# A change to a kernel

A Trainium2 kernel in raw Bass. Each change is traced through the code before it is run; then its result is given, and at the end why.

## The inputs

The reference program's inputs, by name, type and shape:

~~~text
x: float32 [12500, 48]
src: int32 [200000]
dst: int32 [200000]
edge_attr_32: float32 [200000, 32]
edge_attr_48: float32 [200000, 48]
L0_gnn_W1: float32 [128, 128]
L0_gnn_b1: float32 [128]
L0_gnn_W2: float32 [128, 48]
L0_gnn_b2: float32 [48]
L1_gnn_eps: float32 [1]
~~~

## The kernel

This version passes the check below.

~~~python
from contextlib import ExitStack
import concourse.bass as bass
from concourse import mybir
F32 = mybir.dt.float32
I32 = mybir.dt.int32
U32 = mybir.dt.uint32
ALU = mybir.AluOpType
ACT = mybir.ActivationFunctionType
AX = mybir.AxisListType
N = 12500
D = 48
DE = 32
H = 128
E = 200000
P = 128
TILES = 4
GE = P * TILES
UNROLL = 4
WIN = 48
GROUPS = -(-E // (GE * UNROLL)) * UNROLL
ITERS = GROUPS // UNROLL
EPAD = GROUPS * GE
HALVES = GROUPS // 2
GP = GROUPS // 4
BLK = 100
NP = N // BLK
CHUNKS = 10
CB = BLK // CHUNKS
NBANKS = 4
ACCW = P * ITERS
XROWS = N + 1
TROWS = -(-(XROWS + P) // P) * P
NORM_EPS = 1e-5
assert NP * BLK == N and ACCW >= N and GP <= P and CB * D <= GE and WIN + D + DE == P
assert 4 * GE + GROUPS * TILES + TROWS // P * D <= ACCW
def build(nc, x, xT, src_tiles, dst_tiles, dst_groups, e32, e48, w1, w2, b1, b2, eps, ident, iota, center,
          earlier, spare, out):
    ctx = ExitStack()
    with ctx:
        def sb(name, shape, dt=F32):
            return ctx.enter_context(nc.sbuf_tensor(name, shape, dt))
        def pb(name, shape, dt=F32):
            return ctx.enter_context(nc.psum_tensor(name, shape, dt))
        def sem(name):
            return ctx.enter_context(nc.semaphore(name))
        def sems(name, n):
            return [sem(f"{name}{k}") for k in range(n)]
        x1_dram = nc.dram_tensor("x1_dram", (N, D), F32, kind="Internal").ap()
        table = [nc.dram_tensor(f"table{n}_dram", (TROWS, D), F32, kind="Internal").ap() for n in range(2)]
        ident_sb = sb("ident_sb", [P, P])
        iota_sb = sb("iota_sb", [P, WIN])
        center_sb = sb("center_sb", [D, D])
        w1_dst = sb("w1_dst", [D, H])
        w2_sb = sb("w2_sb", [H, D])
        b1_sb = sb("b1_sb", [H, 1])
        b2_sb = sb("b2_sb", [P, D])
        res_scale = sb("res_scale", [P, 1])
        norm_eps = sb("norm_eps", [P, 1])
        zeros = sb("zeros", [D, P])
        ones = sb("ones", [GP, P])
        low = sb("low", [GP, 4])
        high = sb("high", [GP, 4])
        base = sb("base", [GP, 4])
        wide = sb("wide", [GP, 4])
        spread = sb("spread", [GP, GP, 4])
        base_row = sb("base_row", [1, GROUPS], I32)
        n_wide = sb("n_wide", [1, 1])
        n_wide_i = sb("n_wide_i", [1, 1], I32)
        rel = sb("rel", [P, GROUPS + 1, TILES])
        idx = sb("idx", [P, UNROLL, TILES], U32)
        edge = sb("edge", [P, UNROLL, TILES, P])
        e48_sb = sb("e48_sb", [P, UNROLL, TILES, D])
        x_win = sb("x_win", [D, UNROLL, WIN])
        w_edge = sb("w_edge", [P, UNROLL, H])
        edgeT = sb("edgeT", [P, 2, GE])
        hT = sb("hT", [H, 2, GE])
        pre1 = sb("pre1", [P, 2, TILES, D])
        msg = sb("msg", [P, 2, TILES, D])
        acc = [sb("acc0", [D, ACCW]), sb("acc1", [P, ACCW])]
        dst_g = acc[1][0:GP, 0:4 * GE].bitcast(I32)
        dst_t = acc[1][:, 4 * GE:4 * GE + GROUPS * TILES].bitcast(I32)
        zero_table = acc[1][:, 4 * GE + GROUPS * TILES:4 * GE + GROUPS * TILES + TROWS // P * D]
        feats = sb("feats", [NP, BLK, D])
        resid = sb("resid", [NP, BLK, D])
        square = sb("square", [NP, 2, CB, D])
        mean = sb("mean", [NP, BLK])
        var = sb("var", [NP, BLK])
        std = sb("std", [NP, BLK])
        rstd = sb("rstd", [NP, BLK])
        dst_idx = sb("dst_idx", [P, TILES], U32)
        dst_f = sb("dst_f", [P, TILES])
        w_full = sb("w_full", [P, H])
        earlier_sb = sb("earlier_sb", [P, P])
        spare_sb = sb("spare_sb", [P, 1])
        same = sb("same", [P, P])
        same_earlier = sb("same_earlier", [P, P])
        n_earlier = sb("n_earlier", [P, 1])
        to_spare = sb("to_spare", [P, 1])
        target = sb("target", [P, 1], U32)
        addend = sb("addend", [P, D])
        ps_t = [pb(f"ps_t{k}", [P, GE]) for k in range(2)]
        ps_h = [pb(f"ps_h{k}", [H, GE]) for k in range(2)]
        ps_a = pb("ps_a", [WIN, H])
        ps_m = pb("ps_m", [P, TILES, D])
        ps_s = pb("ps_s", [D, WIN])
        ps_nodes = [*ps_t, *ps_h]
        ps_row, ps_merged = ps_t[1][:, 0:P], ps_h[1][:, 0:D]
        s_dst_g = sem("s_dst_g")
        s_dst_t = sem("s_dst_t")
        s_ident = sem("s_ident")
        s_const = sem("s_const")
        s_set = sem("s_set")
        s_spread = sem("s_spread")
        s_wide = sem("s_wide")
        s_windows = sem("s_windows")
        s_n_wide = sem("s_n_wide")
        s_known = sem("s_known")
        s_prologue = sem("s_prologue")
        s_narrow = sem("s_narrow")
        s_general = sem("s_general")
        s_passed = sem("s_passed")
        s_xT = sem("s_xT")
        s_x = sem("s_x")
        s_x1 = sem("s_x1")
        s_out = sem("s_out")
        N_CONST = 14
        def layer_sems(n):
            per_slot = {"idx": 2, "edges": 2, "window": UNROLL, "rows": UNROLL}
            counts = ("onehot", "awin", "stat", "trans", "edgeT", "pre", "h", "msgp", "sum", "msg", "seg", "acc",
                      "nodes", "resid", "square", "var", "std", "norm")
            return {**{w: sems(f"s{n}_{w}", k) for w, k in per_slot.items()}, **{w: sem(f"s{n}_{w}") for w in counts}}
        def general_sems(n):
            counts = ("zeroed", "table", "idx", "edges", "dst", "rows", "trans", "edgeT", "pre", "h", "msgp", "sum",
                      "msg", "row", "same", "merged", "addend", "added", "step")
            return {w: sem(f"g{n}_{w}") for w in counts}
        S0, S1 = layer_sems(0), layer_sems(1)
        G0, G1 = general_sems(0), general_sems(1)
        block = ctx.enter_context(nc.Block())
        def wait_group(eng, s, i, u, back=0):
            if isinstance(i, int) and UNROLL * i + u - back < 0:
                return
            eng.wait_ge(s, i * UNROLL + (u - back + 1))
        def wait_count(eng, s, h, per, n):
            if isinstance(h, int) and per * h + n <= 0:
                return
            eng.wait_ge(s, h * per + n)
        def peeled(eng, body, count=ITERS):
            body(0)
            with eng.Fori(1, count) as i:
                body(i)
        def first_group(i, u):
            return isinstance(i, int) and i == 0 and u == 0
        def by_width(eng, general, windowed):
            eng.wait_ge(s_known, 2)
            wide_groups = eng.value_load(n_wide_i[0:1, 0:1], min_val=0, max_val=GROUPS)
            with eng.If(wide_groups > 0):
                general()
            with eng.Else():
                windowed()
        def store_nodes(sp, S, dram, done):
            nodes = dram.rearrange("(p k) f -> p k f", p=NP)
            for c in range(CHUNKS):
                sp.wait_ge(S["norm"], c + 1)
                sp.dma_start(nodes[:, c * CB:(c + 1) * CB, :], feats[:, c * CB:(c + 1) * CB, :]).then_inc(done, 16)
        @block.sync
        def _(sp):
            def load_idx(done, i, h, slot):
                sp.dma_start(idx[:, slot:slot + 2, :].rearrange("p g t -> p (g t)"),
                             src_tiles[:, bass.ds(i * (UNROLL * TILES) + h * 2 * TILES, 2 * TILES)]).then_inc(done, 16)
            def load_e32(done, half, slot):
                sp.dma_start(edge[:, slot:slot + 2, :, 2 * D:P].rearrange("p g t f -> p (g t) f"),
                             e32[bass.ds(half, 1), :, :].rearrange("a p (t f) -> (a p) t f", f=DE)).then_inc(done, 16)
            def load_e48(done, half, slot):
                sp.dma_start(e48_sb[:, slot:slot + 2, :, :].rearrange("p g t f -> p (g t f)"),
                             e48[bass.ds(half, 1), :, :].rearrange("a p n -> (a p) n")).then_inc(done, 16)
            load_idx(S0["idx"][0], 0, 0, 0)
            sp.dma_start(dst_g, dst_groups).then_inc(s_dst_g, 16)
            load_idx(S0["idx"][1], 0, 1, 2)
            sp.dma_start(dst_t, dst_tiles).then_inc(s_dst_t, 16)
            def loads0(i):
                for u in range(UNROLL):
                    if u % 2 == 0:
                        wait_group(sp, S0["trans"], i, u + 1, back=UNROLL)
                        if not isinstance(i, int):
                            load_idx(S0["idx"][u // 2], i, u // 2, u)
                        load_e32(S0["edges"][u // 2], i * 2 + u // 2, u)
                    wait_group(sp, S0["awin"], i, u, back=UNROLL)
                    first = sp.value_load(base_row[0:1, bass.ds(i * UNROLL + u, 1)], min_val=0, max_val=N - WIN)
                    sp.dma_start(x_win[:, u, :], xT[:, bass.ds(first, WIN)]).then_inc(S0["window"][u], 16)
            def loads1(i):
                for h in range(2):
                    wait_group(sp, S1["sum"], i, 2 * h + 1, back=UNROLL)
                    load_idx(S1["idx"][h], i, h, 2 * h)
                    load_e48(S1["edges"][h], i * 2 + h, 2 * h)
            def windowed():
                peeled(sp, loads0)
                sp.wait_ge(S0["trans"], GROUPS)
                loads1(0)
                store_nodes(sp, S0, x1_dram, s_x1)
                with sp.Fori(1, ITERS) as i:
                    loads1(i)
                store_nodes(sp, S1, out, s_out)
                sp.wait_ge(s_x1, 16 * CHUNKS)
                sp.wait_ge(s_out, 16 * CHUNKS)
            def general_layer(G, n):
                def loads(h):
                    wait_count(sp, G["added"], h, 32 * TILES, 0)
                    sp.dma_start(idx[:, 0:2, :].rearrange("p g t -> p (g t)"),
                                 src_tiles[:, bass.ds(h * 2 * TILES, 2 * TILES)]).then_inc(G["idx"], 16)
                    (load_e48 if n else load_e32)(G["edges"], h, 0)
                sp.wait_ge(G["zeroed"], 1)
                sp.dma_start(table[n].rearrange("(p r) f -> p (r f)", p=P), zero_table).then_inc(G["table"], 16)
                peeled(sp, loads, HALVES)
                sp.wait_ge(G["added"], 16 * TILES * GROUPS)
                sp.wait_ge(G["table"], 16)
                sp.dma_start(resid[:, :, :].rearrange("p k f -> p (k f)"),
                             table[n][0:N, :].rearrange("(p k) f -> p (k f)", p=NP)).then_inc(G["table"], 16)
            def general():
                for u in range(UNROLL):
                    sp.wait_ge(S0["rows"][u], 16 * TILES)
                sp.dma_start(feats[:, :, :].rearrange("p k f -> p (k f)"),
                             x[0:N, :].rearrange("(p k) f -> p (k f)", p=NP)).then_inc(s_x, 16)
                general_layer(G0, 0)
                store_nodes(sp, S0, x1_dram, s_x1)
                sp.wait_ge(s_x1, 16 * CHUNKS)
                general_layer(G1, 1)
                store_nodes(sp, S1, out, s_out)
                sp.wait_ge(s_out, 16 * CHUNKS)
            by_width(sp, general, windowed)
        @block.gpsimd
        def _(pool):
            def gather(cols, rows_of, index, done):
                pool.indirect_dma_start(out=cols, out_offset=None, in_=rows_of,
                                        in_offset=bass.IndirectOffsetOnAxis(ap=index, axis=0)).then_inc(done, 16)
            def gathers(S, rows_of, read, i):
                for u in range(UNROLL):
                    pool.wait_ge(S["idx"][u // 2], i * 16 + 16)
                    wait_group(pool, S[read], i, u, back=UNROLL)
                    pool.sem_inc(s_passed, 1)
                    for t in range(TILES):
                        gather(edge[:, u, t, D:2 * D], rows_of, idx[:, u, t:t + 1], S["rows"][u])
            gathers(S0, x, "trans", 0)
            def windowed():
                with pool.Fori(1, ITERS) as i:
                    gathers(S0, x, "trans", i)
                pool.wait_ge(s_x1, 16 * CHUNKS)
                peeled(pool, lambda i: gathers(S1, x1_dram, "sum", i))
            def general_layer(G, n):
                def steps(h):
                    for u in range(2):
                        pool.wait_ge(G["idx"], h * 16 + 16)
                        wait_count(pool, G["dst"], h, 2, u + 1)
                        pool.sem_inc(s_passed, 1)
                        for t in range(TILES):
                            gather(edge[:, u, t, D:2 * D], x1_dram if n else x, idx[:, u, t:t + 1], G["rows"])
                            if n == 0:
                                gather(edge[:, u, t, 0:D], x, dst_idx[:, t:t + 1], G["rows"])
                        for t in range(TILES):
                            wait_count(pool, G["addend"], h, 2 * TILES, u * TILES + t + 1)
                            pool.sem_inc(s_passed, 1)
                            pool.indirect_dma_start(out=table[n], in_=addend[:, :], in_offset=None, compute_op=ALU.add,
                                                    out_offset=bass.IndirectOffsetOnAxis(ap=target[:, :], axis=0),
                                                    ).then_inc(G["added"], 16)
                pool.wait_ge(G["table"], 16)
                peeled(pool, steps, HALVES)
            def general():
                for u in range(UNROLL):
                    pool.wait_ge(S0["rows"][u], 16 * TILES)
                general_layer(G0, 0)
                pool.wait_ge(s_x1, 16 * CHUNKS)
                general_layer(G1, 1)
            by_width(pool, general, windowed)
        @block.scalar
        def _(act):
            act.dma_start(ident_sb[:, :], ident).then_inc(s_ident, 16)
            for dst, src in ((iota_sb, iota), (w1_dst, w1[0:D, :]), (w2_sb, w2), (b1_sb, b1),
                             (b2_sb, b2.to_broadcast([P, D])), (res_scale, eps.to_broadcast([P, 1])),
                             (center_sb, center), (w_full, w1), (earlier_sb, earlier), (spare_sb, spare)):
                act.dma_start(dst[:, :], src).then_inc(s_const, 16)
            for u in range(UNROLL):
                act.dma_start(w_edge[D:P, u, :], w1[D:P, :]).then_inc(s_const, 16)
            act.dma_start(acc[0][:, 0:N], xT).then_inc(s_xT, 16)
            act.wait_ge(s_const, 16 * N_CONST)
            def steps0(i):
                for u in range(UNROLL):
                    wait_group(act, S0["pre"], i, u, back=2)
                    wait_group(act, S0["trans"], i, u)
                    nc.scalar.activation(edgeT[:, u % 2, :], ps_t[u % 2][:, :], ACT.Copy).then_inc(S0["edgeT"], 1)
                    wait_group(act, S0["msgp"], i, u, back=2)
                    wait_group(act, S0["pre"], i, u)
                    nc.scalar.activation(hT[:, u % 2, :], ps_h[u % 2][:, :], ACT.Relu, bias=b1_sb[:, :]).then_inc(S0["h"], 1)
            def steps1(i):
                for u in range(UNROLL):
                    wait_group(act, S1["seg"], i, u, back=2)
                    wait_group(act, S1["sum"], i, u)
                    nc.scalar.activation(msg[:, u % 2, :, :], pre1[:, u % 2, :, :], ACT.Relu).then_inc(S1["msg"], 1)
            def norm(S, in_psum):
                for c in range(CHUNKS + 1):
                    if c < CHUNKS:
                        if c >= 2:
                            act.wait_ge(S["var"], c - 1)
                        if in_psum:
                            act.wait_ge(S["nodes"], c + 1)
                            centred = ps_nodes[c % NBANKS][0:NP, 0:CB * D].rearrange("p (k f) -> p k f", f=D)
                        else:
                            act.wait_ge(S["resid"], c + 1)
                            centred = resid[:, c * CB:(c + 1) * CB, :]
                        nc.scalar.activation(square[:, c % 2, :, :], centred, ACT.Square).then_inc(S["square"], 1)
                    if c >= 1:
                        b = c - 1
                        act.wait_ge(S["var"], b + 1)
                        nc.scalar.activation(std[:, b * CB:(b + 1) * CB], var[:, b * CB:(b + 1) * CB], ACT.Sqrt,
                                             bias=norm_eps[0:NP, :], scale=1.0 / D).then_inc(S["std"], 1)
            def windowed():
                peeled(act, steps0)
                norm(S0, in_psum=True)
                peeled(act, steps1)
                norm(S1, in_psum=False)
            def general_steps0(h):
                for u in range(2):
                    wait_count(act, G0["trans"], h, 2, u + 1)
                    nc.scalar.activation(edgeT[:, 0, :], ps_t[0][:, :], ACT.Copy).then_inc(G0["edgeT"], 1)
                    wait_count(act, G0["pre"], h, 2, u + 1)
                    nc.scalar.activation(hT[:, 0, :], ps_h[0][:, :], ACT.Relu, bias=b1_sb[:, :]).then_inc(G0["h"], 1)
            def general_steps1(h):
                for u in range(2):
                    wait_count(act, G1["sum"], h, 2, u + 1)
                    nc.scalar.activation(msg[:, 0, :, :], pre1[:, 0, :, :], ACT.Relu).then_inc(G1["msg"], 1)
            def general():
                peeled(act, general_steps0, HALVES)
                norm(S0, in_psum=False)
                peeled(act, general_steps1, HALVES)
                norm(S1, in_psum=False)
            act.wait_ge(s_set, 1)
            by_width(act, general, windowed)
        @block.tensor
        def _(pe):
            pe.wait_ge(s_set, 1)
            pe.wait_ge(s_spread, 1)
            nc.tensor.matmul(ps_t[0][:, 0:GROUPS], lhsT=ones[:, :], rhs=spread[:, :, :].rearrange("p q c -> p (q c)"),
                             start=True, stop=True).then_inc(s_windows, 1)
            pe.wait_ge(s_wide, 1)
            nc.tensor.matmul(ps_t[1][:, 0:4], lhsT=ones[:, :], rhs=wide[:, :], start=True, stop=True).then_inc(s_n_wide, 1)
            pe.wait_ge(s_ident, 16)
            pe.wait_ge(s_const, 16 * N_CONST)
            def sum_messages(S, i, u, back):
                wait_group(pe, S["acc"], i, u, back=back + 1)
                wait_group(pe, S["msg"], i, u, back=back)
                v = (u - back) % UNROLL
                for t in range(TILES):
                    last = nc.tensor.matmul(ps_s[:, :], lhsT=msg[:, v % 2, t, :], rhs=edge[:, v, t, 0:WIN],
                                            start=(t == 0), stop=(t == TILES - 1))
                last.then_inc(S["seg"], 1)
            def output_layer(i, u, back):
                v = (u - back) % UNROLL
                wait_group(pe, S0["msg"], i, u, back=back + 1)
                wait_group(pe, S0["h"], i, u, back=back)
                for t in range(TILES):
                    last = nc.tensor.matmul(ps_m[:, t, :], lhsT=hT[:, v % 2, t * P:(t + 1) * P], rhs=w2_sb[:, :],
                                            start=True, stop=True)
                last.then_inc(S0["msgp"], 1)
            def steps0(i):
                for u in range(UNROLL):
                    pe.wait_ge(S0["window"][u], i * 16 + 16)
                    wait_group(pe, S0["stat"], i, u, back=1)
                    pe.wait_ge(S0["edges"][u // 2], i * 16 + 16)
                    wait_group(pe, S0["onehot"], i, u)
                    wait_group(pe, S0["edgeT"], i, u, back=2)
                    pe.wait_ge(S0["rows"][u], i * (16 * TILES) + 16 * TILES)
                    for t in range(TILES):
                        last = nc.tensor.transpose(ps_t[u % 2][:, t * P:(t + 1) * P], edge[:, u, t, :], ident_sb[:, :])
                    last.then_inc(S0["trans"], 1)
                    nc.tensor.matmul(ps_a[:, :], lhsT=x_win[:, u, :], rhs=w1_dst[:, :], start=True, stop=True).then_inc(S0["awin"], 1)
                    if not first_group(i, u):
                        output_layer(i, u, 1)
                    wait_group(pe, S0["stat"], i, u)
                    wait_group(pe, S0["h"], i, u, back=2)
                    wait_group(pe, S0["edgeT"], i, u)
                    nc.tensor.matmul(ps_h[u % 2][:, :], lhsT=w_edge[:, u, :], rhs=edgeT[:, u % 2, :], start=True, stop=True).then_inc(S0["pre"], 1)
                    if not first_group(i, u):
                        sum_messages(S0, i, u, 1)
            def steps1(i):
                for u in range(UNROLL):
                    wait_group(pe, S1["onehot"], i, u)
                    sum_messages(S1, i, u, 0)
            def to_nodes(S, n, freed):
                pe.wait_ge(S["acc"], GROUPS)
                for c in range(CHUNKS):
                    if c >= NBANKS:
                        pe.wait_ge(S[freed], c - NBANKS + 1)
                    for k in range(CB):
                        first = c * CB + k
                        last = nc.tensor.matmul(ps_nodes[c % NBANKS][0:NP, k * D:(k + 1) * D],
                                                lhsT=acc[n][0:D, first:first + (NP - 1) * BLK + 1:BLK],
                                                rhs=center_sb[:, :], start=True, stop=True)
                    last.then_inc(S["nodes"], 1)
            def windowed():
                peeled(pe, steps0)
                output_layer(ITERS, 0, 1)
                sum_messages(S0, ITERS, 0, 1)
                to_nodes(S0, 0, "norm")
                peeled(pe, steps1)
                to_nodes(S1, 1, "resid")
            def merge_tiles(G, h, u):
                for t in range(TILES):
                    n = u * TILES + t
                    wait_count(pe, G["dst"], h, 2, u + 1)
                    wait_count(pe, G["same"], h, 2 * TILES, n)
                    nc.tensor.transpose(ps_row, dst_f[:, t:t + 1].to_broadcast([P, P]), ident_sb[:, :]).then_inc(G["row"], 1)
                    wait_count(pe, G["addend"], h, 2 * TILES, n)
                    wait_count(pe, G["msg"], h, 2, u + 1)
                    wait_count(pe, G["same"], h, 2 * TILES, n + 1)
                    nc.tensor.matmul(ps_merged, lhsT=same[:, :], rhs=msg[:, 0, t, :], start=True, stop=True).then_inc(G["merged"], 1)
            def general_steps0(h):
                for u in range(2):
                    pe.wait_ge(G0["edges"], h * 16 + 16)
                    wait_count(pe, G0["rows"], h, 64 * TILES, (u + 1) * 32 * TILES)
                    for t in range(TILES):
                        last = nc.tensor.transpose(ps_t[0][:, t * P:(t + 1) * P], edge[:, u, t, :], ident_sb[:, :])
                    last.then_inc(G0["trans"], 1)
                    wait_count(pe, G0["edgeT"], h, 2, u + 1)
                    nc.tensor.matmul(ps_h[0][:, :], lhsT=w_full[:, :], rhs=edgeT[:, 0, :], start=True, stop=True).then_inc(G0["pre"], 1)
                    wait_count(pe, G0["h"], h, 2, u + 1)
                    for t in range(TILES):
                        last = nc.tensor.matmul(ps_m[:, t, :], lhsT=hT[:, 0, t * P:(t + 1) * P], rhs=w2_sb[:, :], start=True, stop=True)
                    last.then_inc(G0["msgp"], 1)
                    merge_tiles(G0, h, u)
            def general_steps1(h):
                for u in range(2):
                    merge_tiles(G1, h, u)
            def general():
                pe.wait_ge(s_known, 2)
                peeled(pe, general_steps0, HALVES)
                peeled(pe, general_steps1, HALVES)
            by_width(pe, general, windowed)
        @block.vector
        def _(dve):
            def linked(s):
                count = [0]
                def link(ins):
                    count[0] += 1
                    ins.then_inc(s, 1)
                    dve.wait_ge(s, count[0])
                return link
            link = linked(s_prologue)
            nc.vector.memset(zeros[:, :], 0.0)
            nc.vector.memset(norm_eps[:, :], NORM_EPS)
            nc.vector.memset(rel[:, GROUPS:GROUPS + 1, :], -1.0)
            link(nc.vector.memset(ones[:, :], 1.0))
            dve.sem_inc(s_set, 1)
            dve.wait_ge(s_dst_g, 16)
            by_group = dst_g.rearrange("p (g e) -> p g e", g=4)
            link(nc.vector.tensor_reduce(low[:, :], by_group, AX.X, ALU.min))
            link(nc.vector.tensor_scalar(base[:, :], low[:, :], float(N - WIN), None, ALU.min))
            dve.wait_ge(s_ident, 16)
            nc.vector.tensor_tensor(spread[:, :, :], ident_sb[0:GP, 0:GP].unsqueeze(2).to_broadcast([GP, GP, 4]),
                                    base[:, :].unsqueeze(1).to_broadcast([GP, GP, 4]), ALU.mult).then_inc(s_spread, 1)
            link(nc.vector.tensor_reduce(high[:, :], by_group, AX.X, ALU.max))
            link(nc.vector.tensor_tensor(high[:, :], high[:, :], base[:, :], ALU.subtract))
            nc.vector.tensor_scalar(wide[:, :], high[:, :], float(WIN), None, ALU.is_ge).then_inc(s_wide, 1)
            dve.wait_ge(s_windows, 1)
            nc.vector.tensor_copy(base_row[:, :], ps_t[0][0:1, 0:GROUPS]).then_inc(s_known, 1)
            dve.wait_ge(s_n_wide, 1)
            link(nc.vector.tensor_reduce(n_wide[:, :], ps_t[1][0:1, 0:4], AX.X, ALU.add))
            nc.vector.tensor_copy(n_wide_i[:, :], n_wide[:, :]).then_inc(s_known, 1)
            dve.wait_ge(s_dst_t, 16)
            link(nc.vector.tensor_tensor(rel[:, 0:GROUPS, :], dst_t.rearrange("p (g t) -> p g t", t=TILES),
                                         ps_t[0][:, 0:GROUPS].unsqueeze(2).to_broadcast([P, GROUPS, TILES]), ALU.subtract))
            dve.wait_ge(s_const, 16 * N_CONST)
            link(nc.vector.tensor_scalar(res_scale[:, :], res_scale[:, :], 2.0, None, ALU.add))
            def onehot(S, i, u, ahead=0):
                wait_group(dve, S["seg"], i, u, back=UNROLL - ahead)
                for t in range(TILES):
                    last = nc.vector.tensor_scalar(edge[:, (u + ahead) % UNROLL, t, 0:WIN], iota_sb[:, :],
                                                   rel[:, bass.ds(i * UNROLL + u + ahead, 1), t], None, ALU.is_equal)
                last.then_inc(S["onehot"], 1)
            def accumulate(S, n, i, u, back):
                first = dve.value_load(base_row[0:1, bass.ds(i * UNROLL + (u - back), 1)], min_val=0, max_val=N - WIN)
                wait_group(dve, S["acc"], i, u, back=back + 1)
                wait_group(dve, S["seg"], i, u, back=back)
                nc.vector.tensor_tensor(acc[n][0:D, bass.ds(first, WIN)], acc[n][0:D, bass.ds(first, WIN)], ps_s[:, :], ALU.add).then_inc(S["acc"], 1)
            def add_b2(done, slot):
                nc.vector.tensor_tensor(msg[:, slot, :, :], ps_m[:, :, :], b2_sb[:, :].unsqueeze(1).to_broadcast([P, TILES, D]),
                                        ALU.add).then_inc(done, 1)
            def offset_messages(i, u, back):
                wait_group(dve, S0["seg"], i, u, back=back + 2)
                wait_group(dve, S0["msgp"], i, u, back=back)
                add_b2(S0["msg"], (u - back) % 2)
            def steps0(i):
                nc.vector.tensor_copy(acc[1][0:D, bass.ds(i * P, P)], zeros[:, :])
                for u in range(UNROLL):
                    wait_group(dve, S0["pre"], i, u, back=UNROLL)
                    wait_group(dve, S0["awin"], i, u)
                    nc.vector.tensor_copy(w_edge[0:WIN, u, :], ps_a[:, :]).then_inc(S0["stat"], 1)
                    onehot(S0, i, u, ahead=1)
                    if not first_group(i, u):
                        offset_messages(i, u, 1)
                        accumulate(S0, 0, i, u, 1)
            def steps1(i):
                for u in range(UNROLL):
                    onehot(S1, i, u, ahead=1)
                    wait_group(dve, S1["msg"], i, u, back=2)
                    dve.wait_ge(S1["edges"][u // 2], i * 16 + 16)
                    dve.wait_ge(S1["rows"][u], i * (16 * TILES) + 16 * TILES)
                    nc.vector.tensor_tensor(pre1[:, u % 2, :, :], edge[:, u, :, D:2 * D], e48_sb[:, u, :, :], ALU.add).then_inc(S1["sum"], 1)
                    if not first_group(i, u):
                        accumulate(S1, 1, i, u, 1)
            def chunk(t, c):
                return t[:, c * CB:(c + 1) * CB]
            def over_features(t):
                return t.unsqueeze(2).to_broadcast([NP, CB, D])
            def norm(S, link, center, in_psum):
                for c in range(CHUNKS + 1):
                    if c < CHUNKS:
                        center(c)
                        dve.wait_ge(S["square"], c + 1)
                        nc.vector.tensor_reduce(chunk(var, c), square[:, c % 2, :, :], AX.X, ALU.add).then_inc(S["var"], 1)
                    if c >= 1:
                        b = c - 1
                        centred = (ps_nodes[b % NBANKS][0:NP, 0:CB * D].rearrange("p (k f) -> p k f", f=D) if in_psum
                                   else resid[:, b * CB:(b + 1) * CB, :])
                        dve.wait_ge(S["std"], b + 1)
                        link(nc.vector.reciprocal(chunk(rstd, b), chunk(std, b)))
                        nc.vector.tensor_tensor(feats[:, b * CB:(b + 1) * CB, :], centred, over_features(chunk(rstd, b)), ALU.mult).then_inc(S["norm"], 1)
            def windowed():
                link = linked(s_narrow)
                def center1(c):
                    dve.wait_ge(S1["nodes"], c + 1)
                    summed = ps_nodes[c % NBANKS][0:NP, 0:CB * D].rearrange("p (k f) -> p k f", f=D)
                    nc.vector.scalar_tensor_tensor(resid[:, c * CB:(c + 1) * CB, :], feats[:, c * CB:(c + 1) * CB, :],
                                                   res_scale[0:NP, :], summed, ALU.mult, ALU.add).then_inc(S1["resid"], 1)
                onehot(S0, 0, 0)
                dve.wait_ge(s_xT, 16)
                peeled(dve, steps0)
                offset_messages(ITERS, 0, 1)
                accumulate(S0, 0, ITERS, 0, 1)
                onehot(S1, 0, 0)
                norm(S0, link, lambda c: None, in_psum=True)
                peeled(dve, steps1)
                accumulate(S1, 1, ITERS, 0, 1)
                dve.wait_ge(s_x1, 16 * CHUNKS)
                norm(S1, link, center1, in_psum=False)
            def general_layer(G, S, n, link):
                per_half = [0]
                def steps(h):
                    count = [0]
                    def step(ins):
                        count[0] += 1
                        ins.then_inc(G["step"], 1)
                        wait_count(dve, G["step"], h, per_half[0], count[0])
                    for u in range(2):
                        dst_of = dst_t[:, bass.ds(h * (2 * TILES) + u * TILES, TILES)]
                        if n == 0:
                            step(nc.vector.tensor_scalar(dst_idx[:, :], dst_of, 0.0, None, ALU.add))
                        nc.vector.tensor_scalar(dst_f[:, :], dst_of, 0.0, None, ALU.add).then_inc(G["dst"], 1)
                        if n == 0:
                            wait_count(dve, G["msgp"], h, 2, u + 1)
                            add_b2(G["msg"], 0)
                        else:
                            dve.wait_ge(G["edges"], h * 16 + 16)
                            wait_count(dve, G["rows"], h, 32 * TILES, (u + 1) * 16 * TILES)
                            nc.vector.tensor_tensor(pre1[:, 0, :, :], edge[:, u, :, D:2 * D], e48_sb[:, u, :, :], ALU.add).then_inc(G["sum"], 1)
                        for t in range(TILES):
                            m = u * TILES + t
                            wait_count(dve, G["dst"], h, 2, u + 1)
                            wait_count(dve, G["row"], h, 2 * TILES, m + 1)
                            nc.vector.tensor_scalar(same[:, :], ps_row, dst_f[:, t:t + 1], None, ALU.is_equal).then_inc(G["same"], 1)
                            wait_count(dve, G["same"], h, 2 * TILES, m + 1)
                            step(nc.vector.tensor_tensor(same_earlier[:, :], same[:, :], earlier_sb[:, :], ALU.mult))
                            step(nc.vector.tensor_reduce(n_earlier[:, :], same_earlier[:, :], AX.X, ALU.add))
                            step(nc.vector.tensor_tensor(to_spare[:, :], spare_sb[:, :], dst_f[:, t:t + 1], ALU.subtract))
                            step(nc.vector.scalar_tensor_tensor(to_spare[:, :], n_earlier[:, :], 0.0, to_spare[:, :], ALU.is_gt, ALU.mult))
                            wait_count(dve, G["added"], h, 32 * TILES, 16 * m)
                            step(nc.vector.tensor_tensor(target[:, :], to_spare[:, :], dst_f[:, t:t + 1], ALU.add))
                            wait_count(dve, G["merged"], h, 2 * TILES, m + 1)
                            nc.vector.tensor_copy(addend[:, :], ps_merged).then_inc(G["addend"], 1)
                    per_half[0] = count[0]
                def center(c):
                    r, f = resid[:, c * CB:(c + 1) * CB, :], feats[:, c * CB:(c + 1) * CB, :]
                    if n == 0:
                        link(nc.vector.tensor_tensor(r, r, f, ALU.add))
                    else:
                        link(nc.vector.scalar_tensor_tensor(r, f, res_scale[0:NP, :], r, ALU.mult, ALU.add))
                    link(nc.vector.tensor_reduce(chunk(mean, c), r, AX.X, ALU.add))
                    link(nc.vector.tensor_scalar(chunk(mean, c), chunk(mean, c), 1.0 / D, None, ALU.mult))
                    nc.vector.tensor_tensor(r, r, over_features(chunk(mean, c)), ALU.subtract).then_inc(S["resid"], 1)
                nc.vector.memset(zero_table, 0.0).then_inc(G["zeroed"], 1)
                peeled(dve, steps, HALVES)
                dve.wait_ge(G["table"], 32)
                norm(S, link, center, in_psum=False)
            def general():
                link = linked(s_general)
                dve.wait_ge(s_x, 16)
                general_layer(G0, S0, 0, link)
                dve.wait_ge(s_x1, 16 * CHUNKS)
                general_layer(G1, S1, 1, link)
            by_width(dve, general, windowed)
def kernel(**inputs):
    import numpy as np
    import concourse.bacc as bacc
    from concourse.bass_utils import run_bass_kernel_spmd
    x, src, dst = (np.asarray(inputs[k]) for k in ("x", "src", "dst"))
    e32, e48 = np.asarray(inputs["edge_attr_32"]), np.asarray(inputs["edge_attr_48"])
    def padded_rows(a, rows, fill):
        out = np.full((rows,) + a.shape[1:], fill, a.dtype)
        out[:a.shape[0]] = a
        return out
    def by_halves(a):
        f = a.shape[1]
        a = padded_rows(a, EPAD, 0).reshape(HALVES, 2, P, TILES * f)
        return np.ascontiguousarray(a.transpose(0, 2, 1, 3)).reshape(HALVES, P, 2 * TILES * f)
    def by_tiles(a, fill):
        a = padded_rows(a, EPAD, fill).reshape(GROUPS, P, TILES)
        return np.ascontiguousarray(a.transpose(1, 0, 2)).reshape(P, GROUPS * TILES)
    arrays = {
        "x": padded_rows(x, XROWS, 0),
        "xT": np.ascontiguousarray(x.T),
        "src_tiles": by_tiles(src, 0).view(np.uint32),
        "dst_tiles": by_tiles(dst, N),
        "dst_groups": padded_rows(dst, EPAD, dst[-1]).reshape(GP, 4 * GE),
        "e32": by_halves(e32),
        "e48": by_halves(e48),
        "w1": np.asarray(inputs["L0_gnn_W1"]),
        "w2": np.asarray(inputs["L0_gnn_W2"]),
        "b1": np.asarray(inputs["L0_gnn_b1"]).reshape(H, 1),
        "b2": np.asarray(inputs["L0_gnn_b2"]).reshape(1, D),
        "eps": np.asarray(inputs["L1_gnn_eps"]).reshape(1, 1),
        "ident": np.eye(P, dtype=np.float32),
        "iota": np.tile(np.arange(WIN, dtype=np.float32), (P, 1)),
        "center": (np.eye(D) - 1.0 / D).astype(np.float32),
        "earlier": np.tril(np.ones((P, P), np.float32), -1),
        "spare": (N + 1 + np.arange(P, dtype=np.float32)).reshape(P, 1),
    }
    nc = bacc.Bacc("TRN2", target_bir_lowering=False, num_devices=1)
    args = [nc.dram_tensor(k, a.shape, mybir.dt.from_np(a.dtype), kind="ExternalInput").ap() for k, a in arrays.items()]
    out = nc.dram_tensor("out", (N, D), F32, kind="ExternalOutput").ap()
    build(nc, *args, out)
    return run_bass_kernel_spmd(nc, [arrays], core_ids=[0]).results[0]["out"]
~~~

## The check

Each version is built for the chip and then run in the instruction-level simulator with its race detector on. The run must end, and the outputs must be finite and agree with the reference within bounds. A version can fail by a data race, a semaphore race, a deadlock, NaN or inf, wrong values, a read of memory that it has not written, or a refusal by the build. The simulator fills memory that was never written with NaN and refuses most reads of bytes that still belong to an earlier tile.

## Change 1, to the kernel above

~~~diff
--- before.py
+++ after.py
@@ -591,6 +591,7 @@
             def general():
                 link = linked(s_general)
                 dve.wait_ge(s_x, 16)
+                dve.wait_ge(s_xT, 16)
                 general_layer(G0, S0, 0, link)
                 dve.wait_ge(s_x1, 16 * CHUNKS)
                 general_layer(G1, S1, 1, link)
@@ -601,6 +602,8 @@
     from concourse.bass_utils import run_bass_kernel_spmd
     x, src, dst = (np.asarray(inputs[k]) for k in ("x", "src", "dst"))
     e32, e48 = np.asarray(inputs["edge_attr_32"]), np.asarray(inputs["edge_attr_48"])
+    o = np.random.RandomState(1).permutation(E)
+    src, dst, e32, e48 = src[o], dst[o], e32[o], e48[o]
     def padded_rows(a, rows, fill):
         out = np.full((rows,) + a.shape[1:], fill, a.dtype)
         out[:a.shape[0]] = a
~~~

### Trace

1. Hunk 1: `dve.wait_ge(s_xT, 16)` added in the vector engine's `general()`, after the `s_x` wait. It touches only `s_xT`. Hunk 2: `src, dst, e32, e48` are permuted together by one permutation of `E`. Array shapes stay; the dst order, `n_wide` and so the branch in `by_width` change.

2. Added wait: `act.dma_start(acc[0][:, 0:N], xT).then_inc(s_xT, 16)` runs unconditionally before any branch. Nothing else increments it. The wait ends at 16 and holds no other producer that this DMA needs.

3. Branch: GROUPS=392, HALVES=196, GP=98. A shuffled group of 512 edges spans nearly 12500 nodes, so `high - base >= 48` holds and `n_wide` is near 392. That lies within `max_val=GROUPS`, so all five engines take `general()`. Padding of `dst_groups` by the new `dst[-1]` is still a valid node.

4. Does PE overwrite `ps_t[0]` while DVE computes `rel` after `s_known` 2? The first transpose waits `G0["rows"]` >= 128. Those gathers wait `G["dst"]`, incremented after `link` of `rel`. Ordered.

5. Old prologue gathers: do they collide with new loads? SP and Pool each wait `S0["rows"][u]` at 64 for four slots before reusing `idx` or `edge`.

6. Loads: `loads(0)` is free, `loads(1)` waits `added` >= 128, `loads(195)` 24960. A half makes 8 scatters of 16 = 128, so the count fits. Each scatter follows `merged`, which follows `msg` and the slot's reads, so `idx`, `edge`, `e48_sb` are free. Layer 1 begins only after 16*4*392 = 25088 = 196*128.

7. Gathers: layer 0 gives 8 per group, 128 counts, 256 per half, matching `64 * TILES`; layer 1 gives 64 and 128. Can group 1's gathers fill group 0's count? Pool first waits for group 0's four `addend` values, which need PE past its rows wait (or DVE's in layer 1). No. The largest count is 50176; whether a semaphore can hold that is left open here.

8. Pipeline at h=0, u=0: dst=1, rows=128, trans=1, edgeT=1, pre=1, h=1, msgp=1, msg=1. For u=1 PE has already waited `edgeT` 1 and `h` 1, so `ps_t[0]` and `ps_h[0]` are read out. `ps_m` is free since `merge_tiles` waited `msg`. Layer 1's `pre1` and `msg` slot 0 are reused after DVE waits `merged` 4.

9. Tile m: PE waits `same` >= 8h+m before `ps_row`, DVE waits `row` 8h+m+1. PE waits `same` 8h+m+1 and `addend` 8h+m before `ps_merged`. These are banks `ps_t[1]` and `ps_h[1]`, so each reader is finished before rewriting. `same` is rewritten only after `merged` m.

10. DVE read-after-write needs a wait or an explicit drain; the Trainium skill's Vector page says that the per-op DRAIN does not make it safe. `step` closes these: 2*(1+4*5)=42 in layer 0, 2*4*5=40 in layer 1; `per_half[0]` is set after `body(0)`, before the loop body is traced. `same` waits on its own count. `dst_f` also waits `dst`.

11. Duplicate indices: the Trainium skill's DMA page says a repeated row in one accumulating scatter keeps just one addend. `same` gives every duplicate the full sum, the lower-triangle `earlier` leaves the first occurrence, the rest go to 12501+p. The maximum 12628 is below TROWS=12672. Padding goes to row 12500, inside `x` with 12501 rows too.

12. Successive scatters to the same row: `target` is written after `added` >= 128h+16m and the next scatter waits `addend`. The earlier scatter has landed. The first waits `G["table"]` 16 for zeroing.

13. Aliases in `acc[1]`: `dst_g` columns 0 to 2047, `dst_t` 2048 to 3615, `zero_table` 3616 to 8367. Disjoint. The layer 1 memset follows `table` 32 of layer 0.

14. Norm: `resid` loads after all additions; DVE waits 32. The centring chain is linked; `square`, `var` and `std` are waited in both directions. Layer 0 adds `x` from `feats`, as `acc[0]` seeded with xT does. Layer 1 rewrites `feats` after `s_x1` 160. The `s_general` count continues across layers.

15. Values: permuting all four arrays alike leaves each node's sum unchanged apart from fp32 order. The float indices are exact.

16. No fault was found. The riskiest new access is the accumulating scatter into `table[n]`; `wait_count(dve, G["added"], h, 32 * TILES, 16 * m)` before `target` closes it. The open remainder is the large semaphore counts and run length. The forecast is a pass.

Verdict before the run: it passes the check (chance of passing: 88 in 100).

### Result

The version passed the check.

## Why change 1 passed

A near version failed with a semaphore race:

~~~text
SemaphoreRace: The program ends on core 0 but no engine of the core is ordered after these semaphore increments. Wait for each on core 0 before the program ends (a plain Pool drain also waits for Pool's own DMAs):
  semaphore $114 s_xT: Activation (I-1133) (incremented it to 16)
~~~

From that version to this one:

~~~diff
--- before.py
+++ after.py
@@ -592,4 +592,5 @@
                 link = linked(s_general)
                 dve.wait_ge(s_x, 16)
+                dve.wait_ge(s_xT, 16)
                 general_layer(G0, S0, 0, link)
                 dve.wait_ge(s_x1, 16 * CHUNKS)
~~~

The rule comes from the message: at program end some engine must be ordered after each DMA's semaphore increment. `act.dma_start(acc[0][:, 0:N], xT).then_inc(s_xT, 16)` is issued by the scalar engine before `by_width`, so it runs whichever branch is taken. In the passing kernel the vector engine's `windowed()` collects it with `dve.wait_ge(s_xT, 16)` before `steps0` adds into `acc[0]`. The general path never reads `acc[0]` and takes `x` through `feats` under `s_x`, so before this change nothing there waited on `s_xT`. That gap matters only when `wide_groups > 0`; the near version, which differs from this one only in the wait, is the first kernel's unchanged `build` run on the shuffled edges.

The near version lacks just the added `dve.wait_ge(s_xT, 16)` in `general()`. The checker then named `s_xT`, the Activation instruction I-1133 and the value 16: no engine was ordered after that increment. With the line, the vector engine passes it only at 16. For a DMA, the Trainium skill's DMA page says that only the full 16 means all data landed. The wait cannot hang, because the DMA precedes the branch and depends on nothing that the vector engine does later. The general path's own gathers, merges and scatters keep their waits.

On a chip. No chip run of this version is shown, and a pass in the simulator leaves that open.

The trace in hindsight. The forecast was right, but the trace did not name what the added line does. Step 2 showed that the wait can be met: one unconditional DMA, ending at 16. It never asked whether any engine was ordered after that DMA in `general()` without the wait, which is the fault that the near version shows. Step 16 gave the place of greatest risk to the accumulating scatter; its `G["added"]` wait does hold, yet the near run points at `s_xT`.

The recount agrees: 392 groups, 196 halves, 128 per half for `added`, 42 and 40 steps, 50176 as the largest rows count, 12628 below 12672, and columns up to 8367. The pass settles, for the checker only, the doubt in step 7 about large semaphore counts and the run length left open in step 16.

To carry over. When inputs send a kernel down another runtime branch, list each DMA started before the branch that no engine waits for outside it, and check that each side waits for its semaphore (a plain Pool drain also waits for Pool's own DMAs), even where that side never reads the loaded buffer.
